# A change to a kernel

A Trainium2 kernel in raw Bass. Each change is traced through the code before it is run; then its result is given, and at the end why.

## The inputs

The reference program's inputs, by name, type and shape:

~~~text
L0_attn_x: float32 [16, 512, 256]
L0_attn_ln1_g: float32 [256]
L0_attn_ln1_b: float32 [256]
L0_attn_ln2_g: float32 [256]
L0_attn_ln2_b: float32 [256]
L0_attn_W_qkv: float32 [256, 768]
L0_attn_W_O: float32 [256, 256]
L0_attn_b_O: float32 [256]
L0_attn_W_ug: float32 [256, 384]
L0_attn_b_ug: float32 [384]
L0_attn_B_w: float32 [256, 128]
L0_attn_A: float32 [128]
L0_attn_C_w: float32 [128, 256]
L0_attn_mlp_W1: float32 [256, 1024]
L0_attn_mlp_b1: float32 [1024]
L0_attn_mlp_W2: float32 [1024, 256]
L0_attn_mlp_b2: float32 [256]
L0_ffn_gate_w: float32 [256, 8]
L0_ffn_dense_1_w: float32 [8, 1024, 256]
L0_ffn_dense_1_b: float32 [8, 1024]
L0_ffn_dense_2_w: float32 [8, 256, 512]
L0_ffn_dense_2_b: float32 [8, 256]
L0_c: float32 [16, 256]
L0_wmod: float32 [256, 1536]
~~~

## The kernel

This version passes the check below. Parts that the changes do not touch are left out, as marked.

~~~python
import math
from contextlib import ExitStack
import concourse.bass as bass
from concourse import mybir
ALU = mybir.AluOpType
ACT = mybir.ActivationFunctionType
AX = mybir.AxisListType
F32 = mybir.dt.float32
F16 = mybir.dt.float16
BF16 = mybir.dt.bfloat16
I32 = mybir.dt.int32
U32 = mybir.dt.uint32
P = 128
D = 256
KD = D // P
L = 512
TT = L // P
WIN = 64
# ... lines 19 to 38 left out
        self.sem, self.per = sem, per
    def at(self, i, n):
        return max(i * self.per + n, 0) if isinstance(i, int) else i * self.per + n
class Memory:
    def __init__(self, nc, ctx, phase):
        self.nc, self.ctx, self.phase = nc, ctx, phase
    def sb(self, name, shape, dt=F32):
        return self.ctx.enter_context(self.nc.sbuf_tensor(self.phase + name, shape, dt))
    def ps(self, name, shape, dt=F32):
        return self.ctx.enter_context(self.nc.psum_tensor(self.phase + name, shape, dt))
    def counter(self, name, per=1):
        return Counter(self.ctx.enter_context(self.nc.semaphore(self.phase + name)), per)
def wait_alone(eng, sem, value, passed):
    eng.wait_ge(sem, value).then_inc(passed.sem, 1)
def seed_inverse_root(dve, sig, i, n, var, v, y):
    dve.tensor_scalar(v, var, EPS, None, ALU.add).then_inc(sig.sem, 1)
# ... lines 55 to 57 left out
    dve.tensor_scalar(y.bitcast(I32), y.bitcast(I32), -1.0, float(0x5F3759DF), ALU.mult, ALU.add
                      ).then_inc(sig.sem, 1)
def refine_inverse_root(pool, sig, i, n, v, y, a, passed):
    for _ in range(3):
        for op in (lambda: pool.tensor_tensor(a, y, y, ALU.mult),
                   lambda: pool.tensor_tensor(a, a, v, ALU.mult),
                   lambda: pool.tensor_scalar(a, a, -0.5, 1.5, ALU.mult, ALU.add),
# ... lines 65 to 68 left out
def inverse_root(dve, sig, i, var, v, y, a):
    n = 0
    steps = [lambda: dve.tensor_scalar(v, var, EPS, None, ALU.add),
             lambda: dve.tensor_scalar(y.bitcast(I32), v.bitcast(I32), 1, None, ALU.logical_shift_right),
             lambda: dve.tensor_scalar(y.bitcast(I32), y.bitcast(I32), -1.0, float(0x5F3759DF), ALU.mult, ALU.add),
             lambda: dve.tensor_scalar(v, v, -0.5, None, ALU.mult)]
    for _ in range(3):
        steps += [lambda: dve.tensor_tensor(a, y, y, ALU.mult),
                  lambda: dve.tensor_tensor(a, a, v, ALU.mult),
                  lambda: dve.scalar_tensor_tensor(out=y, in0=a, scalar=1.5, in1=y, op0=ALU.add, op1=ALU.mult)]
    for step in steps:
        step().then_inc(sig.sem, 1)
        n += 1
        dve.wait_ge(sig.sem, sig.at(i, n))
def hi_lo_products(pe, out, lhs, rhs, start, stop):
    pe.matmul(out, lhs[0], rhs[0], start=start, stop=False)
    pe.matmul(out, lhs[0], rhs[1], start=False, stop=False)
# ... lines 86 to 92 stand in the diff
            (w["g"], din["Wg"], None), (w["o"], din["WO"], None), (w["c"], din["Cw"], None),
            (w["w1"], din["W1"], None), (w["w2"], din["W2"], None), (w["gate"], din["gate_w"], None),
        ]
        self.rows = [(w["bg3"], din["b_g"]), (w["bo3"], din["b_O"]), (w["b23"], din["mlp_b2"])]
        m = Memory(nc, ctx, "setup_")
        self.stage = [m.sb(f"stage{j}", [P, dst[0].shape[1], dst[0].shape[2]]) for j, (dst, _, _) in enumerate(self.jobs)]
        self.added = m.sb("added", [P, KD, S])
        self.wmod = m.sb("wmod", [P, KD, 6 * D])
        self.cT = m.sb("cT", [P, KD, self.NB])
        self.th = m.sb("th", [P, KD, self.NB])
        self.sc = m.sb("sc", [P, KD, self.NB])
# ... lines 104 to 111 left out
        self.c_in = m.counter("c_in")
        self.b_in = m.counter("b_in")
# ... lines 114 to 116 left out
        self.mod_mm = m.counter("mod_mm")
# ... lines 118 to 121 left out
        self.low = m.counter("low")
# ... lines 123 to 126 left out
        self.made = m.counter("made")
        self.bparts = m.counter("bparts")
# ... lines 129 to 133 left out
        self.mod_in = [m.counter(f"mod_in{n}") for n in range(3)]
    def arrived(self, eng, j):
        eng.wait_ge(self.job_in[self.group[j]].sem, (16, 16, 32, 48, 48)[self.group[j]])
    def load_modulation(self, act):
        act.dma_start(self.cT[:], self.din["cT"]).then_inc(self.c_in.sem, 16)
        src = self.din["wmod"].rearrange("(k p) n -> p k n", p=P)
        for n in range(3):
            act.dma_start(self.wmod[:, :, n * 512:(n + 1) * 512], src[:, :, n * 512:(n + 1) * 512]
                          ).then_inc(self.mod_in[n].sem, 16)
    def load_job(self, sp, j):
        _, src, plus = self.jobs[j]
        sp.dma_start(self.stage[j][:], src.rearrange("(k p) n -> p k n", p=P)).then_inc(self.job_in[self.group[j]].sem, 16)
        if plus is not None:
            sp.dma_start(self.added[:], plus.rearrange("(k p) n -> p k n", p=P)).then_inc(self.job_in[self.group[j]].sem, 16)
    def load_vectors(self, sp):
        w, din = self.w, self.din
        for dst, src in ((w["g1"], din["ln1_g"]), (w["b1"], din["ln1_b"]), (w["bu"], din["b_u"]), (w["A"], din["A"]),
                         (w["g2"], din["ln2_g"]), (w["b2"], din["ln2_b"]), (w["mb1"], din["mlp_b1"])):
            sp.dma_start(dst[:], src).then_inc(self.v_in.sem, 16)
        for j, (_, b) in enumerate(self.rows):
            sp.dma_start(self.brow[:, j, :], b.rearrange("(a n) -> a n", a=1)).then_inc(self.b_in.sem, 16)
    def store_shift_and_scale(self, sp):
        sp.wait_ge(self.mod_sb.sem, 2)
        sp.dma_start(self.scratch["mod"][:, 0:2 * D], self.mod[:, 0:2 * D]).then_inc(self.mod_out.sem, 16)
    def store_rest(self, sp):
        sp.wait_ge(self.mod_sb.sem, 13)
        sp.dma_start(self.scratch["mod"][:, 2 * D:], self.mod[:, 2 * D:]).then_inc(self.mod_out.sem, 16)
    def store_bias_rows(self, sp):
        sp.wait_ge(self.bparts.sem, 5)
        for j, (dst, _) in enumerate(self.rows):
# ... lines 164 to 172 stand in the diff
        sp.dma_start(queue.rearrange("(p n) d -> p n d", n=BLANK), self.blank[0:queue.shape[0] // BLANK, :, :]
                     ).then_inc(self.blank_out.sem, 16)
        for dst, width in ((xs, 2 * D), (out, D)):
            sp.dma_start(dst[self.n_rows:self.n_rows + ROWS, :].rearrange("(r p) d -> p r d", p=P),
                         self.zeros[:, :, 0:width]).then_inc(self.blank_out.sem, 16)
    def tanh(self, act):
        act.wait_ge(self.c_in.sem, 16)
# ... lines 180 to 187 left out
    def low_part(self, eng, j, done):
        dst = self.jobs[j][0]
        eng.wait_ge(self.high.sem, j + 1)
# ... lines 191 to 196 stand in the diff
                last = pe.matmul(self.pm[n][0:self.NB, :], self.sc[:, k, :], self.wmod[:, k, n * 512:(n + 1) * 512],
                                 start=(k == 0), stop=(k == KD - 1))
            last.then_inc(self.mod_mm.sem, 1)
    def silu(self, dve):
        dve.wait_ge(self.tanh_c.sem, 1)
        dve.scalar_tensor_tensor(out=self.sc[:], in0=self.th[:], scalar=1.0, in1=self.cT[:], op0=ALU.add,
                                 op1=ALU.mult).then_inc(self.silu_c.sem, 1)
# ... lines 204 to 210 stand in the diff
        dve.wait_ge(self.mod_sb.sem, done)
        dve.tensor_scalar(scale_, scale_, 1.0, None, ALU.add).then_inc(self.mod_sb.sem, 1)
    def floor_gate(self, dve, half, done):
# ... lines 214 to 221 left out
        dve.scalar_tensor_tensor(out=gate_, in0=self.sgn[:], scalar=-1.0, in1=gate_, op0=ALU.add,
                                 op1=ALU.mult).then_inc(self.mod_sb.sem, 1)
    def first_modulation(self, dve):
        self.copy_modulation(dve, 0)
        self.raise_scale(dve, 0, 1)
    def other_modulation(self, dve):
        self.floor_gate(dve, 0, 4)
        self.raise_scale(dve, 1, 8)
        self.floor_gate(dve, 1, 9)
    def add_drive(self, dve):
        src = self.stage[2]
        self.arrived(dve, 2)
        dve.tensor_tensor(src[:], src[:], self.added[:], ALU.add).then_inc(self.summed.sem, 1)
    def parity(self, dve):
        dve.wait_ge(self.grouped.sem, 1)
        dve.tensor_reduce(self.w["parity"][:], self.maskg[:], AX.X, ALU.add).then_inc(self.shaped.sem, 1)
    def negate(self, dve):
        dve.wait_ge(self.low.sem, 6)
        for part in range(2):
            dve.tensor_scalar(self.w["nc"][part][:], self.w["c"][part][:], -1.0, None, ALU.mult
                              ).then_inc(self.shaped.sem, 1)
    def split_rows(self, pool):
        pool.wait_ge(self.b_in.sem, 48)
        for q in range(3):
            pool.tensor_copy(self.parts[:, :, q, :], self.brow[:]).then_inc(self.bparts.sem, 1)
            pool.wait_ge(self.bparts.sem, 2 * q + 1)
            if q < 2:
                pool.tensor_tensor(self.brow[:], self.brow[:], self.parts[:, :, q, :], ALU.subtract
                                   ).then_inc(self.bparts.sem, 1)
                pool.wait_ge(self.bparts.sem, 2 * q + 2)
    def constants(self, pool):
        n = 0
        def step(ins):
            nonlocal n
            n += 1
            ins.then_inc(self.filled.sem, 1)
            pool.wait_ge(self.filled.sem, n)
        step(pool.memset(self.w["identf"][:], 1.0))
        step(pool.affine_select(out=self.w["identf"][:], in_=self.w["identf"][:], compare_op=ALU.is_equal, fill=0.0,
                                base=0, pattern=[[-1, P]], channel_multiplier=1))
        for name in ("identb", "identh"):
            step(pool.tensor_copy(self.w[name][:], self.w["identf"][:]))
        pool.sem_inc(self.made.sem, 1)
        step(pool.memset(self.maskg[:], 1.0))
        for par in range(2):
            v = self.maskg[:, par, :]
            step(pool.affine_select(out=v, in_=v, compare_op=ALU.is_ge, fill=0.0, base=-DH * par,
                                    pattern=[[-2 * DH, 4]], channel_multiplier=1))
            step(pool.affine_select(out=v, in_=v, compare_op=ALU.is_ge, fill=0.0, base=DH * par + DH - 1,
                                    pattern=[[2 * DH, 4]], channel_multiplier=-1))
        pool.sem_inc(self.grouped.sem, 1)
        for name in ("bg3", "bo3", "b23"):
            step(pool.memset(self.w[name][:], 0.0))
        for name in ("twoI", "maskq", "shift"):
            step(pool.memset(self.w[name][:], 0.0))
        step(pool.tensor_copy(self.w["twoI"][0:WIN, 0:WIN], self.w["identf"][0:WIN, 0:WIN]))
        step(pool.tensor_copy(self.w["twoI"][0:WIN, WIN:P], self.w["identf"][0:WIN, 0:WIN]))
        for var in range(2):
            v = self.w["maskq"][0:WIN, var, :, :]
            step(pool.affine_select(out=v, in_=v, compare_op=ALU.is_gt, fill=MASKED, base=0,
                                    pattern=[[0, 4], [1, P]], channel_multiplier=-1))
            step(pool.affine_select(out=v, in_=v, compare_op=ALU.is_ge, fill=MASKED, base=WIN,
                                    pattern=[[0, 4], [-1, P]], channel_multiplier=1))
            if var == 1:
                step(pool.affine_select(out=v, in_=v, compare_op=ALU.is_ge, fill=MASKED, base=-WIN,
                                        pattern=[[0, 4], [1, P]], channel_multiplier=0))
        step(pool.memset(self.w["pick"][:], -1.0))
        step(pool.affine_select(out=self.w["pick"][:], in_=self.w["pick"][:], compare_op=ALU.is_equal, fill=0.0,
                                base=0, pattern=[[-1, 4], [0, P]], channel_multiplier=1))
        step(pool.memset(self.w["before"][:], 1.0))
        step(pool.affine_select(out=self.w["before"][:], in_=self.w["before"][:], compare_op=ALU.is_gt, fill=0.0,
                                base=0, pattern=[[1, P]], channel_multiplier=-1))
# ... lines 294 to 306 stand in the diff
        pool.wait_ge(self.blanked.sem, 2)
        pool.iota(self.blank[:, :, 0:1].bitcast(I32), pattern=[[0, BLANK // ROWS], [1, ROWS]], base=self.n_rows,
                  channel_multiplier=0).then_inc(self.blanked.sem, 1)
def mixer(nc, din, w, scratch, out, NB):
    with ExitStack() as ctx:
        m = Memory(nc, ctx, "mixer_")
        x = m.sb("x", [P, TT, D])
        shsc = m.sb("shsc", [P, 2, D])
        nrm = m.sb("nrm", [P, TT, D])
# ... lines 316 to 322 left out
        xTf = m.sb("xTf", [P, KD, L])
        Qh = m.sb("Qh", [P, 2, NW, 2, WIN], F16)
        Ql = m.sb("Ql", [P, 2, NW, 2, WIN], F16)
        xTh, xTl, V, mx = (w[n] for n in ("xTh", "xTl", "V", "mx"))
        Kt = m.sb("Kt", [P, 2, 2, L], F16)
        Kz = w["Kz"]
        drv = m.sb("drv", [P, L])
        st = m.sb("st", [P, L])
        sth = m.sb("sth", [P, L], F16)
        stl = m.sb("stl", [P, L], F16)
        prob = m.sb("prob", [P, 2, PAIRS * P])
        rden = m.sb("rden", [P, 2, KD, WIN])
        on = m.sb("on", [P, 2, KD, WIN])
        oTh = m.sb("oTh", [P, 2, L], F16)
        oTl = m.sb("oTl", [P, 2, L], F16)
        mix = m.sb("mix", [P, TT, D])
        x1 = m.sb("x1", [P, TT, D])
        sc = m.ps("sc", [P, 4, 512])
        pj = m.ps("pj", [P, 2, 512])
        pv = m.ps("pv", [P, 512])
        pm = m.ps("pm", [P, 512])
        maxT = pm[:, 0:P // 2].bitcast(BF16)
        x_bank = k_bank = [sc[:, 0, :], sc[:, 1, :]]
# ... lines 346 to 350 left out
        x_in = m.counter("x_in", 16 * TT + 16)
# ... lines 352 to 356 left out
        s_norm0 = m.counter("s_norm0", 4)
        s_h = m.counter("s_h", 2)
        s_norm1 = m.counter("s_norm1", 4)
# ... lines 360 to 393 left out
        mixed = m.counter("mixed", TT)
        x1_sb = m.counter("x1_sb", TT)
        x1_out = m.counter("x1_out", 16)
# ... lines 397 to 403 stand in the diff
        NORMS = {2: (5, 6), 3: (7,), NW: (8,)}
        def by_window(ap):
            return ap.rearrange("p (n q) -> p n q", n=NW)
        def loop(eng, body):
            body(0, False)
            with eng.Fori(1, NB - 1) as b:
                body(b, False)
# ... lines 411 to 419 stand in the diff
            def load_x(b):
                for t in range(TT):
                    load_tile(b, t)
            def load_modulation(b):
# ... lines 424 to 429 stand in the diff
                    sp.dma_start(Kz[r, j % 2, :, :, WIN:], Kt[r, :, :, :]).then_inc(k_spread.sem, 16)
                if isinstance(b, int) and b == 0:
                    start.store_bias_rows(sp)
                sp.wait_ge(x1_sb.sem, x1_sb.at(b, 0))
                sp.wait_ge(s_h.sem, s_h.at(b, 2))
                sp.dma_start(hres[:], h[:]).then_inc(h_kept.sem, 16)
                if isinstance(b, int) and b == 0:
# ... lines 437 to 439 left out
                gate = scratch["mod"][bass.ds(b, 1), 5 * D:6 * D].to_broadcast([P, D])
                for n, (part, t) in enumerate((("gate", 0), ("gate", 1), ("x", 0), ("gate", 2), ("x", 1), ("gate", 3),
                                               ("x", 2), ("x", 3))):
                    if more and n == 0:
                        sp.wait_ge(s_h.sem, s_h.at(b, 4))
                    else:
                        sp.wait_ge(maxed.sem, maxed.at(b, n + 1))
                    if part == "gate":
                        sp.dma_start(scratch["xs"][bass.ds(b * L + t * P, P), D:2 * D], gate
                                     ).then_inc(gate_out.sem, 16)
                    elif more:
                        load_tile(b + 2, t)
                if more:
                    load_modulation(b + 2)
# ... lines 454 to 471 stand in the diff
            body(NB - 2, False)
            body(NB - 1, False)
# ... lines 474 to 478 left out
        def _(pe):
            def transpose_x(b):
                pe.wait_ge(s_norm1.sem, s_norm1.at(b, 4))
                pe.wait_ge(maxed.sem, maxed.at(b, 0))
                for k in range(KD):
                    for t in range(TT):
                        last = pe.transpose(x_bank[k][:, t * P:(t + 1) * P], nrm[:, t, k * P:(k + 1) * P],
                                            w["identf"][:])
                    last.then_inc(xT_mm.sem, 1)
            def columns(out, weight, c, done):
                for k in range(KD):
                    last = hi_lo_products(pe, out, [a[:, k, c:c + P] for a in weight],
                                          [a[:, k, WIN:] for a in (xTh, xTl)], k == 0, k == KD - 1)
                last.then_inc(done.sem, 1)
            def value_rows(u):
                for i in range(2):
                    t0 = WIN * (2 * u + i)
# ... lines 496 to 500 left out
            def made_once(b, *made):
                if isinstance(b, int) and b == 0:
                    for sig, count in made:
                        pe.wait_ge(sig.sem, count)
            def project_keys(b):
                made_once(b, (start.made, 2), (start.low, 3))
# ... lines 507 to 564 left out
            def values(b, n):
# ... lines 566 to 570 left out
                for g in range(KD):
                    for a in range(2):
                        for j in range(4):
                            at = (j // 2 * 4 + g * 2 + j % 2) * P + WIN * a
                            r = slice(2 * DH * j, 2 * DH * j + 2 * DH)
                            pe.matmul(pvT[n % 2][r, 0, g, :], V[:, n, 4 * g + j, a, :], prob[:, n % 2, at:at + WIN],
                                      start=(a == 0), stop=(a == 1))
                heads = prob[:, n % 2, :].rearrange("p (h g j a q) -> p h j a g q", h=2, g=KD, j=2, a=2)
                for a in range(2):
                    for j in range(4):
                        r = slice(2 * DH * j, 2 * DH * j + 2 * DH)
# ... lines 582 to 584 left out
            def gates(b, u):
                pe.wait_ge(v_sb.sem, v_sb.at(b, 2 * u + 2))
                for i in range(2):
                    out, tok = gate_bank[u][:, i * D:(i + 1) * D], WIN + (2 * u + i) * P
# ... lines 589 to 593 left out
            def outputs(b, t):
# ... lines 595 to 602 left out
                tok = slice(t * P, (t + 1) * P)
# ... lines 604 to 608 left out
                hi_lo_products(pe, att, [sth[:, tok], stl[:, tok]], [a[:, 0, :] for a in w["nc"]], False, False)
                pe.matmul(att, w["ones"][:], w["bo3"][:], start=False, stop=True).then_inc(out_mm.sem, 1)
            def body(b, last):
# ... lines 612 to 618 stand in the diff
                    if s == 0:
                        pe.wait_ge(mixed.sem, mixed.at(b, 0))
                        value_rows(3)
# ... lines 622 to 631 left out
                    if s == NW:
                        made_once(b, (start.shaped, 3))
# ... lines 634 to 639 left out
                    if s == 0:
                        made_once(b, (start.low, 6), (start.bsplit, 16 * 9))
# ... lines 642 to 650 left out
            pe.wait_ge(start.made.sem, 1)
# ... lines 652 to 655 left out
        def _(act):
            def affine(b):
# ... lines 658 to 663 left out
                for k in range(KD):
                    act.wait_ge(xT_f.sem, xT_f.at(b, k + 1))
                    act.copy(xTh[:, k, WIN:], xTf[:, k, :]).then_inc(xT_hi.sem, 1)
# ... lines 667 to 676 left out
            def body(b, last):
                for c in range(2):
                    act.wait_ge(q_mm.sem, q_mm.at(b, c + 1))
                    for par in range(2):
                        act.mul(Qh[:, c, :, par, :], by_window(q_bank[c]), w["parity"][:, par:par + 1]
                                ).then_inc(q_hi.sem, 1)
# ... lines 683 to 688 stand in the diff
                    act.copy(blocks[:, :, 0:4:3, :],
                             v_bank[u].rearrange("p (m a d) -> p m a d", m=2 * PAIRS, a=2)
                             ).then_inc(v_sb.sem, 1)
                for s in steps:
                    if 0 <= s - 1 < NW:
                        n = s - 1
                        act.wait_ge(k_scores.sem, k_scores.at(b, n + 1))
                        act.activation(prob[:, n % 2, :].rearrange("p (c j) -> p c j", c=2), sc[:, 2:4, :],
# ... lines 697 to 702 left out
                    if 0 <= s - 3 < NW:
                        n = s - 3
                        act.wait_ge(o_norm.sem, o_norm.at(b, n + 1))
                        act.copy(oTh[:, :, WIN * n:WIN * n + WIN], on[:, n % 2, :, :]).then_inc(oT_hi.sem, 1)
# ... lines 707 to 710 left out
            start.load_modulation(act)
# ... lines 712 to 721 left out
        def moments(dve, b, src, tiles):
            for t in tiles:
                dve.bn_stats(stats[:, t, :], src[:, t, :]).then_inc(s_stats.sem, 1)
# ... lines 725 to 735 left out
        def layer_norms(dve, b, part):
            if part == 0:
                dve.wait_ge(x_in.sem, x_in.at(b, 16 * TT + 16))
# ... lines 739 to 741 left out
            if part == 2:
                dve.wait_ge(xT_mm.sem, xT_mm.at(b, 0))
                normalize(dve, b, x, 0, s_norm0)
            if part == 5:
                dve.wait_ge(s_h.sem, s_h.at(b, 2))
                moments(dve, b, h, (0, 1))
            if part == 6:
                moments(dve, b, h, (2, 3))
            if part == 7:
                aggregate(dve, b, 1)
            if part == 8:
                normalize(dve, b, h, 1, s_norm1)
        @block.vector
        def _(dve):
            def split_x(b):
                for k in range(KD):
                    dve.wait_ge(xT_hi.sem, xT_hi.at(b, k + 1))
                    dve.tensor_tensor(xTl[:, k, WIN:], xTf[:, k, :], xTh[:, k, WIN:], ALU.subtract
                                      ).then_inc(xT_lo.sem, 1)
            def mix_tokens(b, t):
# ... lines 762 to 764 left out
                dve.scalar_tensor_tensor(out=mix[:, t, :], in0=mix[:, t, :], scalar=1.0, in1=out_bank[t][:, 0:D],
                                         op0=ALU.add, op1=ALU.mult).then_inc(gated.sem, 1)
                dve.wait_ge(gated.sem, gated.at(b, t + 1))
                dve.scalar_tensor_tensor(out=mix[:, t, :], in0=mix[:, t, :], scalar=0.5,
                                         in1=out_bank[t][:, D:], op0=ALU.mult, op1=ALU.add
# ... lines 770 to 775 left out
            def body(b, last):
# ... lines 777 to 779 left out
                for c in range(2):
                    dve.wait_ge(q_hi.sem, q_hi.at(b, 2 * c + 2))
                    for par in range(2):
# ... lines 783 to 802 stand in the diff
                        dve.reciprocal(rden[:, n % 2, :, :], pvT[n % 2][:, 1, :, :]).then_inc(recip.sem, 1)
                        dve.wait_ge(recip.sem, recip.at(b, n + 1))
                        if n > 1:
# ... lines 806 to 808 left out
                    if not last:
                        for part in NORMS.get(s, ()):
                            layer_norms(dve, b + 1, part)
# ... lines 812 to 814 left out
                    if s == 0:
                        dve.wait_ge(drive_sb.sem, drive_sb.at(b, 1))
                        dve.wait_ge(st_lo.sem, st_lo.at(b, 0))
                        dve.tensor_tensor_scan(st[:], w["A"][:, 0:1].to_broadcast([P, L]), drv[:], 0.0, ALU.mult,
                                               ALU.add).then_inc(scanned.sem, 1)
# ... lines 820 to 827 left out
            def refine(half):
                n = 10 * half
                for step in [lambda: dve.tensor_scalar(ve[:], ve[:], -0.5, None, ALU.mult)] + 3 * [
                        lambda: dve.tensor_tensor(nt[:], rs[:], rs[:], ALU.mult),
                        lambda: dve.tensor_tensor(nt[:], nt[:], ve[:], ALU.mult),
                        lambda: dve.scalar_tensor_tensor(out=rs[:], in0=nt[:], scalar=1.5, in1=rs[:], op0=ALU.add,
                                                         op1=ALU.mult)]:
                    step().then_inc(root_first.sem, 1)
                    n += 1
                    dve.wait_ge(root_first.sem, n)
            def normalize_first(src, done):
                for t in range(TT):
# ... lines 840 to 872 stand in the diff
        def _(pool):
            def inverse_deviation(b, half):
                pool.wait_ge(s_seed.sem, s_seed.at(b, SEED * (half + 1)))
                refine_inverse_root(pool, s_rstd, b, NEWTON * half, ve[:], rs[:], nt[:], pool_passed)
            def modulate(b):
                pool.wait_ge(s_norm0.sem, s_norm0.at(b, 4))
                pool.wait_ge(h_kept.sem, h_kept.at(b, 0))
                pool.tensor_tensor(h[:], nrm[:], shsc[:, 1:2, :].to_broadcast([P, TT, D]), ALU.mult
                                   ).then_inc(s_h.sem, 1)
                pool.wait_ge(s_h.sem, s_h.at(b, 1))
                pool.tensor_tensor(h[:], h[:], shsc[:, 0:1, :].to_broadcast([P, TT, D]), ALU.add
                                   ).then_inc(s_h.sem, 1)
            def body(b, last):
# ... lines 886 to 892 left out
                else:
                    for j in range(6, 9):
                        start.low_part(pool, j, start.low_late)
                for n in range(NW):
                    tok = slice(WIN * n, WIN * n + WIN)
# ... lines 898 to 900 left out
                pool.wait_ge(h_kept.sem, h_kept.at(b, 16))
                pool.wait_ge(x1_out.sem, x1_out.at(b, 0))
                for t in range(TT):
# ... lines 904 to 910 stand in the diff
            pool.sem_inc(s_h.sem, 2)
            pool.sem_inc(s_rstd.sem, 2 * NEWTON)
            loop(pool, body)
# ... lines 914 to 917 left out
def mlp(nc, din, w, x_w, scratch, out, NB, keep, capacity):
    assert NB <= 2 * E
    with ExitStack() as ctx:
        m = Memory(nc, ctx, "mlp_")
# ... lines 922 to 925 left out
        shsc = m.sb("shsc", [P, 2, D])
        nrm = m.sb("nrm", [P, TT, D])
# ... lines 928 to 930 left out
        xTf = m.sb("xTf", [P, KD, L])
        xT = [m.sb(n, [P, KD, L], F16) for n in ("xTh", "xTl")]
        hid = m.sb("hid", [P, HB, L])
        hd = [m.sb(n, [P, FMC, L], F16) for n in ("hidh", "hidl")]
        stage = m.sb("stage", [P, PIECE])
        piece = expert_pieces(din, x_w, stage)
# ... lines 937 to 954 left out
        pj = m.ps("pj", [P, 2, 512])
# ... lines 956 to 991 left out
        block = ctx.enter_context(nc.Block(no_gpsimd_drain=True))
# ... lines 993 to 1011 left out
        def _(sp):
            def load_x1(b):
                sp.dma_start(xa[:], rows_of(scratch["x1"], b)).then_inc(xa_in.sem, 16)
            def body(b, behind, last):
# ... lines 1016 to 1019 left out
                for src, area, _ in piece(b):
                    sp.dma_start(area, src).then_inc(piece_in.sem, 16)
                sp.wait_ge(x2_sb.sem, x2_sb.at(b, 0))
                sp.dma_start(xb[:], rows_of(scratch["x1"], b)).then_inc(xb_in.sem, 16)
                sp.dma_start(x[:], rows_of(din["x"], b)).then_inc(xb_in.sem, 16)
                sp.dma_start(ga[:], scratch["mod"][bass.ds(b, 1), 2 * D:3 * D].rearrange("a (i d) -> a i d", i=1)
                             .to_broadcast([P, 1, D])).then_inc(xb_in.sem, 16)
                sp.wait_ge(s_h2.sem, s_h2.at(b, 0))
                sp.dma_start(shsc[:], scratch["mod"][bass.ds(b, 1), 3 * D:5 * D]
                             .rearrange("a (i d) -> a i d", i=2).to_broadcast([P, 2, D])).then_inc(sh_in.sem, 16)
# ... lines 1030 to 1171 left out
        def _(dve):
# ... lines 1173 to 1201 left out
            def scale_x2(a):
                dve.wait_ge(sh_in.sem, sh_in.at(a, 16))
                dve.wait_ge(row_lo.sem, row_lo.at(a, 0))
                for t in range(TT):
                    dve.scalar_tensor_tensor(out=h2[:, t, :], in0=x2[:, t, :], scalar=mv[:, 1, t, 0:1],
                                             in1=shsc[:, 1, :], op0=ALU.subtract, op1=ALU.mult).then_inc(t_norm.sem, 1)
            def shift_x2(a):
                for t in range(TT):
                    dve.wait_ge(t_norm.sem, t_norm.at(a, t + 1))
                    dve.scalar_tensor_tensor(out=h2[:, t, :], in0=h2[:, t, :], scalar=rs[:, 1, t:t + 1],
                                             in1=shsc[:, 0, :], op0=ALU.mult, op1=ALU.add).then_inc(s_h2.sem, 1)
            def split_rows(a):
                dve.wait_ge(s_h2.sem, s_h2.at(a, TT))
                dve.wait_ge(row_out.sem, row_out.at(a, 0))
                dve.wait_ge(hT_mm.sem, hT_mm.at(a, 0))
                dve.tensor_copy(rows[:, :, 0, :], h2[:]).then_inc(row_hi.sem, 1)
                dve.wait_ge(row_hi.sem, row_hi.at(a, 1))
                dve.tensor_tensor(rows[:, :, 1, :], h2[:], rows[:, :, 0, :], ALU.subtract).then_inc(row_lo.sem, 1)
            def choose(a):
                n = 0
                def step(ins, wait=True):
                    nonlocal n
                    ins.then_inc(route.sem, 1)
                    n += 1
                    if wait:
                        wait_alone(dve, route.sem, route.at(a, n), dve_passed)
# ... lines 1228 to 1240 left out
            def place(a):
# ... lines 1242 to 1261 left out
                for k, sign in ((0, 0.5), (1, -0.5)):
                    dve.tensor_scalar(entry[:, :, k, 1], gap[:], sign, 0.5, ALU.mult, ALU.add).then_inc(route.sem, 1)
                dve.wait_ge(counted.sem, counted.at(a, 1))
                dve.tensor_scalar(ids[:], ids[:], float(L), None, ALU.add).then_inc(counted.sem, 1)
# ... lines 1266 to 1271 left out
            def add_x1(b, t):
# ... lines 1273 to 1275 left out
                dve.tensor_tensor(xb[:, t, :], half(po, t), xb[:, t, :], ALU.add).then_inc(out_sb.sem, 1)
# ... lines 1277 to 1325 left out
        def _(pool):
# ... lines 1327 to 1336 left out
            def residual(b):
                pool.wait_ge(x2_out.sem, x2_out.at(b, 0))
                pool.wait_ge(t_norm.sem, t_norm.at(b, 0))
                for t in range(TT):
# ... lines 1341 to 1343 left out
                    pool.tensor_tensor(x2[:, t, :], xb[:, t, :], x[:, t, :], ALU.add).then_inc(x2_sb.sem, 1)
# ... lines 1345 to 1362 left out
def plan(nc, keep, capacity, n_tiles):
    with ExitStack() as ctx:
# ... lines 1365 to 1368 left out
        tile, ex, before, first = (row(n, n_tiles) for n in ("tile", "ex", "before", "first"))
# ... lines 1370 to 1372 left out
        made = m.counter("made")
        planned = m.counter("planned")
        block = ctx.enter_context(nc.Block(no_gpsimd_drain=True))
        @block.gpsimd
        def _(pool):
            pool.iota(start[:], pattern=[[capacity, E]], base=0, channel_multiplier=0,
                      allow_small_or_imprecise_dtypes=True).then_inc(made.sem, 1)
            pool.iota(tile[:], pattern=[[1, n_tiles]], base=0, channel_multiplier=0,
                      allow_small_or_imprecise_dtypes=True).then_inc(made.sem, 1)
            pool.memset(ones[:], 1.0).then_inc(made.sem, 1)
        @block.vector
        def _(dve):
# ... lines 1385 to 1387 left out
            dve.wait_ge(made.sem, 3)
# ... lines 1389 to 1420 left out
def expert_weights(nc, din, x, first):
    with ExitStack() as inner:
# ... lines 1423 to 1430 left out
        def _(sp):
            sp.dma_start(x["b1"][:], din["x_b1"]).then_inc(bias_in.sem, 16)
            sp.dma_start(x["b2"][:], din["x_b2"].rearrange("(a e) d -> a e d", a=1).to_broadcast([P, E, D])
                         ).then_inc(bias_in.sem, 16)
            for n, (src, area, _) in enumerate(jobs):
                sp.wait_ge(split.sem, max(n - 1, 0))
                sp.dma_start(area, src).then_inc(loaded.sem, 16)
# ... lines 1438 to 1445 left out
        def _(dve):
            dve.wait_ge(bias_in.sem, 32)
            dve.tensor_scalar(x["b1"][:, :, FC:], x["b1"][:, :, FC:], 1.0, None, ALU.add).then_inc(bias_up.sem, 1)
# ... lines 1449 to 1451 left out
def experts(nc, w, x, keep, scratch, out, capacity, n_tiles):
# ... lines 1453 to 1458 left out
    with ExitStack() as ctx:
# ... lines 1460 to 1471 left out
        pv = m.ps("pv", [P, 2, 512])
        py = m.ps("py", [P, 2, 512])
# ... lines 1474 to 1485 left out
        block = ctx.enter_context(nc.Block(no_gpsimd_drain=True))
# ... lines 1487 to 1505 left out
        def _(sp):
            def load(tile, i, s):
                r = row_of(sp, tile)
                sp.wait_ge(added[s].sem, added[s].at(i, 0))
                sp.dma_start(entry[:, s, :, :], scratch["queue"][bass.ds(r, ROWS), :].rearrange(
                    "(t p) d -> p t d", p=P)).then_inc(entry_in[s].sem, 16)
# ... lines 1512 to 1596 left out
        def _(dve):
            def body(tile, i, s):
# ... lines 1599 to 1608 left out
                def low(q):
# ... lines 1610 to 1637 left out
        def _(pool):
# ... lines 1639 to 1647 left out
            def scatter(tile, i, s):
# ... lines 1649 to 1651 left out
                for t in range(RT):
                    pool.indirect_dma_start(
                        out=out, out_offset=bass.IndirectOffsetOnAxis(
                            ap=entry[:, s, t, 0:1].bitcast(I32), axis=0),
                        in_=y[:, s % 2, t, :], in_offset=None, compute_op=ALU.add).then_inc(added[s].sem, 16)
# ... lines 1657 to 1728 left out
    NB = a["x"].shape[0]
# ... lines 1730 to 1746 left out
def build(nc, arrays):
    NB = arrays["x"].shape[0]
    capacity = NB * L + ROWS
    din = {n: nc.dram_tensor(f"in_{n}", v.shape, mybir.dt.from_np(v.dtype), kind="ExternalInput").ap()
# ... lines 1751 to 1754 left out
    scratch = {}
    for name, shape, dt in (("mod", (NB, 6 * D), F32), ("x1", (NB, L, D), F32),
                            ("xs", (NB * L + ROWS, 2 * D), F32), ("queue", (queue_rows, 2), F32)):
        scratch[name] = nc.dram_tensor(f"scratch_{name}", shape, dt).ap()
# ... lines 1759 to 1764 left out
    NB = arrays["x"].shape[0]
# ... lines 1766 to 1768 left out
~~~

## The check

Each version is built for the chip and then run in the instruction-level simulator with its race detector on. The run must end, and the outputs must be finite and agree with the reference within bounds. A version can fail by a data race, a semaphore race, a deadlock, NaN or inf, wrong values, a read of memory that it has not written, or a refusal by the build. The simulator fills memory that was never written with NaN and refuses most reads of bytes that still belong to an earlier tile. The race detector takes semaphore waits and drains, with what follows from them, as order. Queue order serves between TensorE's matmuls and transposes, except in the row-tile case below; on another engine it does not order a compute instruction's write after an earlier compute instruction's read, whatever the distance. It also counts as data races, when nothing orders them, two engines on one PSUM bank and 32-partition quadrant, reads included; two matmuls from different row tiles of one tiling mode into one bank and quadrant; and two Pool instructions in which different Q7 cores both read or both write the same 16 partitions, the cores being counted from each operand's start partition. A wait on an engine's compute instruction covers its earlier compute instructions. Most reads of SBUF or PSUM bytes last written under another tensor's name are refused, padding included.

## Change 1, to the kernel above

~~~diff
--- before.py
+++ after.py
@@ -86,7 +86,8 @@
     return pe.matmul(out, lhs[1], rhs[0], start=False, stop=stop)
 class Startup:
     def __init__(self, nc, ctx, din, w, scratch, out, n_rows, banks):
-        self.din, self.w, self.scratch, self.out, self.n_rows, self.pm = din, w, scratch, out, n_rows, banks
+        self.din, self.w, self.scratch, self.out, self.n_rows = din, w, scratch, out, n_rows
+        *self.pm, self.row0 = banks
         self.NB = din["cT"].shape[2]
         self.jobs = [
             (w["qk"], din["Wqk"], None), (w["v"], din["Wv"], None), (w["drive"], din["Bw"], din["Wu"]),
@@ -164,9 +165,9 @@
             for q in range(3):
                 sp.dma_start(dst[q:q + 1, :], self.parts[:, j, q, :]).then_inc(self.bsplit.sem, 16)
     def copy_constants(self, sp):
-        sp.wait_ge(self.bparts.sem, 1)
+        sp.wait_ge(self.made.sem, 2)
         for name in ("twoI", "maskq", "pick"):
-            sp.dma_start(self.w[name][WIN:P], self.w[name][0:WIN]).then_inc(self.b_in.sem, 16)
+            sp.dma_start(self.w[name][WIN:P], self.w[name][0:WIN]).then_inc(self.c_in.sem, 16)
     def store_blanks(self, sp):
         sp.wait_ge(self.blanked.sem, 3)
         queue, out, xs = self.scratch["queue"], self.out, self.scratch["xs"]
@@ -191,6 +192,11 @@
         eng.tensor_tensor(dst[1][:], self.stage[j][:], dst[0][:], ALU.subtract).then_inc(done.sem, 1)
     def modulation(self, pe):
         pe.wait_ge(self.silu_c.sem, 2)
+        pe.wait_ge(self.mod_in[0].sem, 16)
+        for k in range(KD):
+            last = pe.matmul(self.row0, self.sc[:, k, 0:1].to_broadcast([P, P]), self.wmod[:, k, 0:512],
+                             start=(k == 0), stop=(k == KD - 1))
+        last.then_inc(self.mod_mm.sem, 1)
         for n in range(3):
             pe.wait_ge(self.mod_in[n].sem, 16)
             for k in range(KD):
@@ -204,7 +210,7 @@
         dve.wait_ge(self.silu_c.sem, 1)
         dve.tensor_scalar(self.sc[:], self.sc[:], 0.5, None, ALU.mult).then_inc(self.silu_c.sem, 1)
     def copy_modulation(self, dve, n):
-        dve.wait_ge(self.mod_mm.sem, n + 1)
+        dve.wait_ge(self.mod_mm.sem, n + 2)
         dve.tensor_copy(self.mod[:, n * 512:(n + 1) * 512], self.pm[n][0:self.NB, :]).then_inc(self.mod_sb.sem, 1)
     def raise_scale(self, dve, half, done):
         scale_ = self.mod[:, (3 * half + 1) * D:(3 * half + 2) * D]
@@ -294,13 +300,15 @@
         step(pool.memset(self.w["ones"][:], 1.0))
         for name in ("xTh", "xTl"):
             step(pool.memset(self.w[name][:, :, 0:WIN], 0.0))
-        step(pool.memset(self.w["Kz"][:].bitcast(F32), 0.0))
         step(pool.memset(self.w["mx"][:], 0.0))
         step(pool.memset(self.w["halfone"][:], 0.0))
         for a in range(2):
             step(pool.memset(self.w["halfone"][:, a, DH * a:DH * a + DH], 1.0))
-        step(pool.memset(self.w["V"][:], 0.0))
         pool.sem_inc(self.made.sem, 1)
+    def spaces(self, pool):
+        pool.memset(self.w["Kz"][:].bitcast(F32), 0.0).then_inc(self.made.sem, 1)
+        self.split_rows(pool)
+        pool.memset(self.w["V"][:], 0.0).then_inc(self.made.sem, 1)
     def blanks(self, pool):
         pool.memset(self.zeros[:], 0.0).then_inc(self.blanked.sem, 1)
         pool.memset(self.blank[:], 0.0).then_inc(self.blanked.sem, 1)
@@ -397,7 +405,7 @@
         gate_out = m.counter("gate_out", 16 * TT)
         h_first = m.counter("h_first")
         root_first = m.counter("root_first")
-        start = Startup(nc, ctx, din, w, scratch, out, NB * L, [pm[:], pv[:], sc[:, 3, :]])
+        start = Startup(nc, ctx, din, w, scratch, out, NB * L, [pm[:], pv[:], sc[:, 3, :], pj[:, 0, :]])
         block = ctx.enter_context(nc.Block(no_gpsimd_drain=True))
         pvT = [bank[:, 0:2 * KD * WIN].rearrange("p (v g q) -> p v g q", v=2, g=KD) for bank in (pv, pj[:, 1, :])]
         steps = range(NW + 3)
@@ -411,9 +419,6 @@
             body(NB - 1, True)
         @block.sync
         def _(sp):
-            def load(b):
-                load_x(b)
-                load_modulation(b)
             def load_tile(b, t):
                 sp.dma_start(x[:, t, :], din["x"][bass.ds(b, 1), t * P:(t + 1) * P, :].rearrange(
                     "a p d -> (a p) d")).then_inc(x_in.sem, 16)
@@ -424,6 +429,8 @@
                 row = scratch["mod"][bass.ds(b, 1), 0:2 * D].rearrange("a (i d) -> a i d", i=2)
                 sp.dma_start(shsc[:], row.to_broadcast([P, 2, D])).then_inc(x_in.sem, 16)
             def body(b, more):
+                if isinstance(b, int) and b == 0:
+                    sp.wait_ge(start.made.sem, 3)
                 sp.wait_ge(k_lo.sem, k_lo.at(b, 2))
                 for j in range(4):
                     r = slice(32 * j, 32 * j + 32)
@@ -454,18 +461,20 @@
                 sp.wait_ge(x1_sb.sem, x1_sb.at(b, TT))
                 sp.dma_start(scratch["x1"][bass.ds(b, 1), :, :].rearrange("a (t p) d -> p (a t) d", p=P),
                              x1[:]).then_inc(x1_out.sem, 16)
-            load_x(0)
+            for part in (slice(0, P // 2), slice(P // 2, P)):
+                sp.dma_start(x[part, 0, :], din["x"][0, part, :]).then_inc(x_in.sem, 16)
+            for t in range(1, TT):
+                load_tile(0, t)
             start.load_job(sp, 0)
             start.load_vectors(sp)
             for j in range(1, len(start.jobs)):
                 start.load_job(sp, j)
+            sp.wait_ge(s_norm0.sem, 4)
+            load_x(1)
+            start.copy_constants(sp)
             start.store_shift_and_scale(sp)
             sp.wait_ge(start.mod_out.sem, 16)
-            load_modulation(0)
-            sp.wait_ge(s_norm0.sem, 4)
-            sp.wait_ge(s_h.sem, 2)
-            load(1)
-            start.copy_constants(sp)
+            load_modulation(1)
             body(0, True)
             with sp.Fori(1, NB - 2) as b:
                 body(b, True)
@@ -612,7 +621,7 @@
                 project(b)
                 for s in steps:
                     if s == 0:
-                        made_once(b, (start.b_in, 96))
+                        made_once(b, (start.c_in, 64))
                         pe.wait_ge(k_spread.sem, k_spread.at(b, 64))
                     if s < NW:
                         scores_by_query(b, s)
@@ -683,6 +692,8 @@
                 act.wait_ge(drive_mm.sem, drive_mm.at(b, 1))
                 act.wait_ge(scanned.sem, scanned.at(b, 0))
                 act.activation(drv[:], drive_bank, ACT.Identity, bias=w["bu"][:, 0:1]).then_inc(drive_sb.sem, 1)
+                if isinstance(b, int) and b == 0:
+                    act.wait_ge(start.made.sem, 4)
                 for u in range(4):
                     act.wait_ge(v_mm.sem, v_mm.at(b, u + 1))
                     blocks = V[:, 2 * u:2 * u + 2].rearrange("p n i a (c d) -> p (n i) (a c) d", c=2)
@@ -783,20 +794,18 @@
                         dve.scalar_tensor_tensor(out=Ql[:, c, :, par, :], in0=by_window(q_bank[c]),
                                                  scalar=w["parity"][:, par:par + 1], in1=Qh[:, c, :, par, :],
                                                  op0=ALU.mult, op1=ALU.subtract).then_inc(q_lo.sem, 1)
+                if isinstance(b, int) and b == 0:
+                    for j in range(3, 6):
+                        start.low_part(dve, j, start.low)
+                    start.negate(dve)
                 if not last:
                     layer_norms(dve, b + 1, 2)
                 for s in steps:
-                    if isinstance(b, int) and b == 0 and s == 0:
-                        for j in range(3, 6):
-                            start.low_part(dve, j, start.low)
-                        start.negate(dve)
                     if s < NW:
                         dve.wait_ge(q_scores.sem, q_scores.at(b, 2 * s + 2))
                         dve.tensor_reduce(mx[:, s % 2, :].rearrange("p (h r) -> p h r", h=2)[:, :, 0:4],
                                           sc[:, 0:2, :].rearrange("p h (j k) -> p h j k", j=4),
                                           AX.X, ALU.max).then_inc(maxed.sem, 1)
-                    if isinstance(b, int) and b == 0 and s == 3:
-                        start.other_modulation(dve)
                     if 0 <= s - 3 < NW:
                         n = s - 3
                         dve.wait_ge(pv_mm.sem, pv_mm.at(b, n + 1))
@@ -840,33 +849,36 @@
                     dve.tensor_scalar(nrm[:, t, :], src[:, t, :], mv[:, t, 0:1], rs[:, t:t + 1], ALU.subtract,
                                       ALU.mult).then_inc(done.sem, 1)
             start.silu(dve)
-            dve.wait_ge(x_in.sem, 16 * TT)
+            dve.wait_ge(x_in.sem, 16 * TT + 16)
             moments(dve, 0, x, range(TT))
             aggregate(dve, 0, 0)
             dve.wait_ge(s_seed.sem, SEED)
             refine(0)
             normalize_first(x, s_norm0)
-            start.first_modulation(dve)
-            start.low_part(dve, 0, start.low)
-            start.low_part(dve, 1, start.low)
             start.add_drive(dve)
+            dve.wait_ge(start.mod_mm.sem, 1)
             dve.wait_ge(s_norm0.sem, 4)
-            dve.wait_ge(x_in.sem, 16 * TT + 16)
-            for n, (i, op) in enumerate(((1, ALU.mult), (0, ALU.add))):
-                src = nrm if i == 1 else h
-                for t in range(TT):
-                    dve.tensor_tensor(h[:, t, :], src[:, t, :], shsc[:, i, :], op).then_inc(h_first.sem, 1)
-                dve.wait_ge(h_first.sem, 4 * n + 4)
+            for t in range(TT):
+                dve.scalar_tensor_tensor(out=h[:, t, :], in0=start.row0[:, D:], scalar=1.0, in1=nrm[:, t, :],
+                                         op0=ALU.add, op1=ALU.mult).then_inc(h_first.sem, 1)
+            dve.wait_ge(h_first.sem, 4)
+            for t in range(TT):
+                dve.tensor_tensor(h[:, t, :], h[:, t, :], start.row0[:, 0:D], ALU.add).then_inc(h_first.sem, 1)
+            dve.wait_ge(h_first.sem, 8)
             moments(dve, 0, h, range(TT))
             aggregate(dve, 0, 1)
             dve.wait_ge(s_seed.sem, 2 * SEED)
             refine(1)
             normalize_first(h, s_norm1)
+            start.low_part(dve, 0, start.low)
+            start.low_part(dve, 1, start.low)
+            start.low_part(dve, 2, start.low)
             start.parity(dve)
-            start.low_part(dve, 2, start.low)
+            start.first_modulation(dve)
             start.copy_modulation(dve, 1)
             start.copy_modulation(dve, 2)
             split_x(0)
+            start.other_modulation(dve)
             low_keys(0)
             loop(dve, body)
         @block.gpsimd
@@ -904,7 +916,8 @@
                     pool.wait_ge(mixed.sem, mixed.at(b, t + 1))
                     pool.tensor_tensor(x1[:, t, :], mix[:, t, :], hres[:, t, :], ALU.add).then_inc(x1_sb.sem, 1)
             start.constants(pool)
-            start.split_rows(pool)
+            pool.wait_ge(s_norm1.sem, 4)
+            start.spaces(pool)
             start.blanks(pool)
             pool.wait_ge(h_first.sem, 8)
             pool.wait_ge(root_first.sem, 20)
~~~

### Trace

1. Diff, in order.
 - `Startup`: `banks` gains a fourth entry, unpacked to `row0`; `pm` keeps three.
 - `copy_constants`: waits made>=2 instead of bparts>=1; counts on c_in instead of b_in.
 - `modulation`: an extra matmul pair into row0, then mod_mm +1. `copy_modulation` waits n+2.
 - `constants`: the Kz and V memsets leave it; new `spaces` issues Kz, `split_rows`, V, with made going to 3 and 4.
 - row0 = `pj[:, 0, :]`.
 - SP: `load` gone; body 0 waits made>=3; x tile 0 arrives in two halves; `load_x(1)` and the constants move earlier; `load_modulation(0)` and the s_h wait vanish.
 - PE: c_in 64 replaces b_in 96. ACT: made>=4 before the V copies.
 - DVE: low parts 3 to 5 with negate, and other_modulation, move; the first modulation of h reads row0.
 - Pool: s_norm1>=4, then `spaces`.

2. Is the row0 matmul legal and right? The stationary operand is `self.sc[:, k, 0:1].to_broadcast([P, P])`, K=128, M=128, step 0; the moving operand is wmod[:, k, 0:512]. The output is 512 fp32 = 2 KiB, one bank. Every output row m gets sum over k of sc[k,0]*wmod[k,n], which is the mod row of batch 0. start at k=0 and stop at k=1 keep the group whole. PE waits silu_c 2 and mod_in[0] 16 first, so both operands are written.

3. Is h right? Old: nrm times raised scale (shsc index 1, mod columns D:2D with 1 added), plus shift (0:D). New: `in0=row0[:, D:], scalar=1.0, in1=nrm`, ADD then MULT, gives (scale+1)*nrm; then row0[:, 0:D] is added. The values agree, and the printed copy of pm into mod adds no bias. Each VectorE instruction has one PSUM input; the Trainium skill's PSUM page allows at most one. Between the passes stands h_first>=4, and 8 before moments, closing the read-after-write on h.

4. mod_mm: row0 gives 1, then n=0,1,2 give 2,3,4; copy waits 2,3,4. DVE waits 1 before row0. The counts match.

5. Could PE rewrite pj bank 0 while DVE reads it? After the row0 pair PE writes pm, pv and sc bank 3, all other banks. `transpose_x(0)` waits s_norm1>=4, which is raised by normalize_first(h), after h_first>=8; everything in project(0) comes behind that transpose. If PE had transposed before modulation, even the old order would have locked, since h needed mod. No collision.

6. Could PE rewrite pm before the later `first_modulation`? Transposes go to sc 0 and 1. Keys use k_bank, sc 0 and 1, and read xTl, which `split_x(0)` writes after all three copies on DVE. The xT_lo wait of PE is in left-out lines, yet copies 1 and 2 already stood in that place. ACT's affine concerns the transpose banks, so bank 3 of sc is apart from it.

7. c_in: tanh waits 16, and SP now adds 48. Can those 48 satisfy tanh's wait? SP adds them after s_norm0>=4; DVE raises s_norm0 after silu, which waits tanh_c, raised behind ACT's c_in wait. Ordered. Total 16+48=64, PE's new value. The b_in total is now 48, which split_rows wants.

8. copy_constants source: twoI, maskq and pick are each built by `step`, which waits filled, before the second `sem_inc(made)`. So made>=2 covers them, and the rows WIN:P that DMA overwrites were memset before it.

9. made: sequencer increments 1 and 2, then Kz's 3. V's 4 cannot arrive early: the wait bparts>=1 inside split_rows covers the earlier Kz memset. SP waits 3 before the Kz spread; PE waits k_spread 64 before scoring, so Kz zeros are ordered too. ACT waits 4 before writing V; PE reads of V follow v_sb (the `values` wait is left out; gates shows v_sb.at). xTh, xTl, mx and halfone remain under made 2.

10. x_in: trip 0 gives 16+16+3*16 = 80, the value DVE waits. load_x(1) adds 64 and load_modulation(1) 16, reaching 160 = x_in.at(1,80). load_x(1) overwrites x only after s_norm0>=4, when moments and normalization have read it; the 80-wait precedes those, so later increments cannot feed it. The halves cover partitions 0–63 and 64–127 of tile 0.

11. The removed s_h>=2 wait protected shsc against the DVE reads of batch 0. Those reads are gone, so the first shsc write is load_modulation(1), after mod_out 16. Pool's modulate waits s_norm0, behind DVE's x_in wait (160 for batch 1). Later trips keep s_h.at(b,4).

12. Deadlock? DVE to s_norm1 needs x, tanh, row0 and job 2's DMA: all are issued by SP before its s_norm0 wait, or by ACT. Pool waits s_norm1, then b_in 48, issued early by SP. low_part(2) needs summed, raised earlier by add_drive. parity needs grouped, from constants. SP's mod_sb 2 comes from DVE ahead of split_x. bparts 5 follows from Pool. Nothing in Pool's preamble waits on SP's body. ACT's made 4 needs only Pool's chain. PE's k_spread needs made 3 and k_lo, neither behind scoring.

13. Low parts 3–5 moved ahead of `layer_norms(..., 2)`: that part waits on xT_mm, already past, and the maxed reduction still stands after both. negate still waits low 6; shaped reaches 3. ACT's high parts lie in left-out lines; the position relative to scoring is practically unchanged. Parity still precedes split_x, so ACT's read through q_mm is covered.

14. other_modulation before low_keys: mod_sb runs 1,2,3,4, then waits 4, 8, 9 and ends at 13, as store_rest wants. It writes mod columns from 2D on, while store_shift_and_scale reads 0:2D; disjoint.

15. Weighing: no fault found in printed lines. The riskiest new access is DVE's read of row0 in pj bank 0 beside PE; it is closed by `pe.wait_ge(s_norm1.sem, s_norm1.at(b, 4))` and mod_mm>=1. The remaining doubt is left-out waits on b_in, mod_mm or Kz. A pass is expected.

Verdict before the run: it passes the check (chance of passing: 86 in 100).

### Result

The version passed the check. It also gave the right result on a Trainium2 chip.

## Why change 1 passed

A near version failed with a semaphore race:

~~~text
SemaphoreRace: Pool (I-3740) waits for semaphore $151 setup_b_in >= 48, which can be met by SP (I-65) (incremented it to 16), SP (I-66) (incremented it to 32), SP (I-67) (incremented it to 48) and also by SP (I-83) (incremented it to 64), SP (I-84) (incremented it to 80), SP (I-85) (incremented it to 96): on hardware the wait may pass after either.
~~~

From that version to this one:

~~~diff
--- before.py
+++ after.py
@@ -168,5 +168,5 @@
         sp.wait_ge(self.made.sem, 2)
         for name in ("twoI", "maskq", "pick"):
-            sp.dma_start(self.w[name][WIN:P], self.w[name][0:WIN]).then_inc(self.b_in.sem, 16)
+            sp.dma_start(self.w[name][WIN:P], self.w[name][0:WIN]).then_inc(self.c_in.sem, 16)
     def store_blanks(self, sp):
         sp.wait_ge(self.blanked.sem, 3)
@@ -622,5 +622,5 @@
                 for s in steps:
                     if s == 0:
-                        made_once(b, (start.b_in, 96))
+                        made_once(b, (start.c_in, 64))
                         pe.wait_ge(k_spread.sem, k_spread.at(b, 64))
                     if s < NW:
~~~

The easiest place to break is the semaphore that counts `copy_constants`. This change replaces its wait on `bparts`, which Pool raises only after passing `pool.wait_ge(self.b_in.sem, 48)`, with `sp.wait_ge(self.made.sem, 2)`. In the kernel before the change, that `bparts` wait kept the three constant copies behind Pool's wait. Now they follow only `s_norm0` and `made`, while Pool reaches `split_rows` after `s_norm1`, which nothing orders before those copies.

The near version still counted them on `b_in`. The message shows it: SP (I-65) to (I-67) raise it to 16, 32 and 48, and SP (I-83) to (I-85) to 64, 80 and 96, so Pool's wait for 48 can be met by either group. The rule is the message's; that completions of later DMAs can fill a count agrees with the Trainium skill's DMA page.

Here the copies use `.then_inc(self.c_in.sem, 16)` and PE waits `(start.c_in, 64)`, which is 16 from cT plus 3 times 16. `b_in` ends at 48. `c_in` has an earlier wait, `act.wait_ge(self.c_in.sem, 16)`, but it is passed before `tanh_c`, `silu` and `s_norm0`, and SP waits `s_norm0` 4 first.

The trace in hindsight. The forecast was right. Step 7 decided it: it asked whether the added 48 could meet the `tanh` wait, closed that through `silu` and `s_norm0`, and found `b_in` left at 48 for `split_rows`. It did not spell out the race that the near version shows on `b_in`. One clause of step 12 is false: `row0` is not issued by SP or ACT but by PE, in `modulation`, behind ACT's load of `wmod` and DVE's `silu`; its conclusion stands. Steps 5, 6, 9 and 13 rested partly on left-out lines: where PE calls `modulation`, its `xT_lo` wait, the `values` wait and ACT's high parts. The pass settles these for the simulated run, along with the doubt in step 15 about left-out waits on `b_in`, `mod_mm` or Kz; the chip run gave the right result.

To carry over. When a DMA's start is moved ahead of a wait that ordered it after a reader of its semaphore, check every wait on that semaphore for increments that are now ordered neither behind it nor behind the increments that it counts. If the DMA is put on another semaphore, repeat the check there and recount the final total.
